# A change to a kernel

A Trainium2 kernel in raw Bass. Each change is traced through the code before it is run; then its result is given, and at the end why.

## The inputs

From the reference program:

~~~python
kernel_name = 'mk_xattn_seq_d2_seqx_r4_306c3e'
~~~

The reference program's inputs, by name, type and shape:

~~~text
x: float32 [128, 128, 256]
ctx_1024: float32 [128, 128, 256]
L0_xattn_ln1_g: float32 [256]
L0_xattn_ln1_b: float32 [256]
L0_xattn_sa_wq: float32 [256, 256]
L0_xattn_sa_bq: float32 [256]
L0_xattn_sa_wk: float32 [256, 256]
L0_xattn_sa_bk: float32 [256]
L0_xattn_sa_wv: float32 [256, 256]
L0_xattn_sa_bv: float32 [256]
L0_xattn_sa_wo: float32 [256, 256]
L0_xattn_sa_bo: float32 [256]
L0_xattn_ln2_g: float32 [256]
L0_xattn_ln2_b: float32 [256]
L0_xattn_ca_wq: float32 [256, 256]
L0_xattn_ca_bq: float32 [256]
L0_xattn_ca_wk: float32 [256, 256]
L0_xattn_ca_bk: float32 [256]
L0_xattn_ca_wv: float32 [256, 256]
L0_xattn_ca_bv: float32 [256]
L0_xattn_ca_wo: float32 [256, 256]
L0_xattn_ca_bo: float32 [256]
L0_xattn_ln3_g: float32 [256]
L0_xattn_ln3_b: float32 [256]
L0_xattn_fc1_w: float32 [256, 1024]
L0_xattn_fc1_b: float32 [1024]
L0_xattn_fc2_w: float32 [1024, 256]
L0_xattn_fc2_b: float32 [256]
L1_xattn_trans_W: float32 [512, 256]
L1_xattn_trans_b: float32 [256]
~~~

## The kernel

This version passes the check below. Parts that the changes do not touch are left out, as marked.

~~~python
from contextlib import ExitStack
import numpy as np
import concourse.bass as bass
from concourse import mybir
F32 = mybir.dt.float32
F32R = mybir.dt.float32r
BF16 = mybir.dt.bfloat16
ALU = mybir.AluOpType
ACT = mybir.ActivationFunctionType
AX_X = mybir.AxisListType.X
P = 128
TILES = 128
E = 256
KC = E // P
H = 16
HD = E // H
FF = 1024
FC = FF // P
G = 4
M = 2
FP = FC // 2
U = 4
FUSE_LAG = 4
EPS = 1e-5
NEG = -3.0e38
def build(nc, d, out_d):
    ctx = ExitStack()
    with ctx:
        def sb(name, shape, dt=F32):
            return ctx.enter_context(nc.sbuf_tensor(name, shape, dt))
        def sem(name):
            return ctx.enter_context(nc.semaphore(name))
# ... lines 33 to 101 left out
        qs = {c: sb(f"qs_{c}", [P, H, 2, HD], F32R) for c in "sc"}
        qt = dict.fromkeys("sc", sb("qt", [P, G, G, P], F32R))
        nm = {c: sb(f"nm_{c}", [P, G, 32], F32R) for c in "sc"}
        mdiag = dict.fromkeys("sc", sb("mdiag", [P, G, P], F32R))
        pt = dict.fromkeys("sc", sb("pt", [P, G, G, P]))
        stage = [pt["s"][:, :, :, :].rearrange("p b g q -> p (b g q)"), rows_in[:, :, :].rearrange("p r n -> p (r n)")]
        ln_brep = x2b_all[:, 0:3 * KC * P].rearrange("p (l k n) -> p l k n", l=3, k=KC)
        osb = {c: sb(f"osb_{c}", [P, G, P]) for c in "sc"}
        rinv = {c: sb(f"rinv_{c}", [P, H]) for c in "sc"}
        att = dict.fromkeys("sc", sb("att", [P, H, HD]))
        at_hi = dict.fromkeys("sc", sb("at_hi", [P, KC, P], F32R))
        at_lo = dict.fromkeys("sc", sb("at_lo", [P, KC, P], F32R))
# ... lines 114 to 121 left out
        sc = ctx.enter_context(nc.psum_tensor("sc", [P, G, 512], F32))
        A0, A1, B0, C0 = [ctx.enter_context(nc.psum_tensor(n, [P, 512], F32)) for n in ("A0", "A1", "B0", "C0")]
        bank_of = {"s": {"q": A0, "m": A1, "pv": A1, "o": B0, "a": B0, "y": B0},
                   "c": {"q": B0, "m": B0, "pv": B0, "o": B0, "a": B0, "y": B0}}
# ... lines 126 to 141 left out
        sc_ = {c: {n: sem(f"s_{c}_{n}") for n in per_chain} for c in "sc"}
        ln_s = [{n: sem(f"s_ln{k}_{n}") for n in ("st", "mv", "var", "rstd", "xhat")} for k in range(3)]
        BIAS_BANKS = [A0, A1, B0, C0, sc[:, 0, :]]
        F1_BANKS = [A0, B0, A1, C0]
        def tile_of(dram, index):
            if isinstance(index, int):
                return dram[index]
            return dram[bass.ds(index, 1), :, :].rearrange("a p n -> p (a n)")
        def n(at, k=1):
            count = U * at[0] + at[1] + k
            return min(count, TILES) if isinstance(count, int) else count
        def need(eng, sm, count):
            if not isinstance(count, int) or count > 0:
                eng.wait_ge(sm, count)
        def lds(at):
            return 16 * (at[0] + at[1] // U + 1)
# ... lines 158 to 163 left out
        def wview(j):
            name, _, _, _, c0, w = wjobs[j]
            k = wshapes[name][0]
            return (stage[j % 2][:, 0:k * w].rearrange("p (k n) -> p k n", k=k),
                    w_hi[name][:, :, c0:c0 + w], w_lo[name][:, :, c0:c0 + w])
        LN_JOBS = [j for j in range(len(wjobs)) if wjobs[j][2] is not None]
        NBC = 12
        N_CST = 16 * (6 + 6 + 1 + 10)
        def live(at):
            return not isinstance(at[0], int) or 0 <= U * at[0] + at[1] < TILES
        def steps(eng, slot):
            for u in range(U):
                slot(0, u)
            with eng.Fori(1, TILES // U - 1) as i:
                for u in range(U):
                    slot(i, u)
            for u in range(U + FUSE_LAG):
                slot(TILES // U - 1 + u // U, u % U)
        def tiles(i, u):
            return (i, u), (i, u - 1), (i, u - 2), (i, u - FUSE_LAG)
        def group(i, u):
            return 2 * i + u // M if u % M == 1 and live((i, u - 2)) else None
        def before(i, u):
            return 2 * i + u // M - 1
        def read_out(j, groups):
            return FC * (groups - 1) + 2 * (j + 1)
        block = ctx.enter_context(nc.Block())
        @block.sync
        def _(sp):
            def row(dst, name):
                sp.dma_start(dst, d[name].partition_broadcast(P)).then_inc(ld_cst, 16)
            for dst, src in ((ident[:, :], d["c_ident"]), (rope_c[:, :], d["c_rope_c"]), (rope_s[:, :], d["c_rope_s"]),
                             (mask_f, d["c_mask"]), (mask_tf, d["c_mask_t"]), (dmask[:, :], d["c_dmask"])):
                sp.dma_start(dst, src).then_inc(ld_cst, 16)
            for k in range(3):
                sp.dma_start(ln_g[:, k, :], d[f"L0_xattn_ln{k + 1}_g"].rearrange("(k p) -> p k", p=P),
                             allow_slow_non_contiguous=True).then_inc(ld_cst, 16)
                sp.dma_start(ln_b[:, k, :], d[f"L0_xattn_ln{k + 1}_b"].rearrange("(k p) -> p k", p=P),
                             allow_slow_non_contiguous=True).then_inc(ld_cst, 16)
            sp.dma_start(bias_f1[:, :], d["L0_xattn_fc1_b"].rearrange("(k p) -> p k", p=P),
                         allow_slow_non_contiguous=True).then_inc(ld_cst, 16)
            for dst, name in ((bias_sqk[:, 0:E], "L0_xattn_sa_bq"), (bias_sqk[:, E:2 * E], "L0_xattn_sa_bk"),
                              (bias_sv[:, :], "L0_xattn_sa_bv"), (bias_so[:, :], "L0_xattn_sa_bo"),
# ... lines 207 to 210 left out
            for j in range(len(wjobs)):
# ... lines 212 to 218 left out
                else:
                    src_ap = d[src]
                sp.dma_start(wview(j)[0], src_ap.rearrange("(k p) n -> p k n", p=P)).then_inc(ld_w[j % 2], 16)
            def load(at):
                if not live(at):
                    return
                r = at[1] % U
                src = at[0] * U + at[1]
                need(sp, ln_s[0]["xhat"], n(at, -3))
                need(sp, sc_["s"]["xres"], n(at, -3))
                sp.dma_start(x_in[r], tile_of(d["x"], src)).then_inc(ld_x[r], 16)
                need(sp, s["trc"], n(at, -3))
                sp.dma_start(c_in[r], tile_of(d["ctx_1024"], src)).then_inc(ld_c[r], 16)
            def slot(i, u):
                load((i, u + 2))
                f = tiles(i, u)[3]
                if live(f):
                    sp.wait_ge(s["fout"], n(f))
                    sp.dma_start(tile_of(out_d, f[0] * U + f[1]), o_out[f[1] % 2][:, :]).then_inc(st_o[f[1] % 2], 16)
# ... lines 238 to 244 left out
        def _(pe):
            pe.wait_ge(st_cst, 1)
            for m, j in enumerate(LN_JOBS):
                pe.wait_ge(ld_w[j % 2], 16 * (j // 2 + 1))
                raw, ln = wview(j)[0], wjobs[j][2]
                if wjobs[j][0] == "f1":
                    for c in range(FC):
                        for k in range(KC):
                            mm = pe.matmul(BIAS_BANKS[m][:, c:c + 1], raw[:, k, c * P:(c + 1) * P], ln_b[:, ln, k:k + 1],
                                           start=(k == 0), stop=(k == KC - 1))
                else:
                    for k in range(KC):
                        mm = pe.matmul(BIAS_BANKS[m][:, 0:E], ln_brep[:, ln, k, :], raw[:, k, :],
                                       start=(k == 0), stop=(k == KC - 1))
                mm.then_inc(st_bmm, 1)
            pe.wait_ge(st_setup, 1)
            def transposes(out, src, count):
                for k in range(count):
                    t = pe.transpose(out[:, k * P:(k + 1) * P], src[:, k * P:(k + 1) * P], ident[:, :])
                return t
            def split3(out, a_hi, a_lo, b_hi, b_lo, k, first, last):
                pe.matmul(out, a_hi, b_hi, start=first, stop=False, skip_group_check=True)
                pe.matmul(out, a_hi, b_lo, start=False, stop=False, skip_group_check=True)
                return pe.matmul(out, a_lo, b_hi, start=False, stop=last, skip_group_check=True)
            def trc(at):
                v = at[1] + 1
                pe.wait_ge(ld_c[at[1] % U], lds(at))
                need(pe, s["kct_hi"], n(at, 0))
                need(pe, s["kct_lo"], n(at, 0))
                if v % M == 0:
                    need(pe, s["gelu"], read_out(0, before(at[0], v)))
                transposes(A0[:, E:2 * E], c_in[at[1] % U], KC).then_inc(s["trc"], 1)
            def trx(at):
                pe.wait_ge(ln_s[0]["xhat"], n(at))
                transposes(A0[:, 0:E], xhat[0][:, :], KC).then_inc(s["trx"], 1)
            def qk(at):
                u = at[1]
                pe.wait_ge(s["xt_hi"], n(at))
                pe.wait_ge(s["xt_lo"], n(at))
                need(pe, sc_["s"]["mdiag"], n(at, 0))
                need(pe, s["skt_hi"], n(at, 0))
                need(pe, s["skt_lo"], n(at, 0))
                for k in range(KC):
                    mm = split3(A1[:, :], xt_hi[:, k, :], xt_lo[:, k, :], w_hi["sqk"][:, k, :],
                                w_lo["sqk"][:, k, :], k, k == 0, k == KC - 1)
                mm.then_inc(s["qk"], 1)
            def vs(at):
                need(pe, s["xc_hi"], n(at, 0))
                need(pe, s["xc_lo"], n(at, 0))
                pe.wait_ge(s["xt_hi"], n(at))
                pe.wait_ge(s["xt_lo"], n(at))
                for k in range(KC):
                    mm = split3(A0[:, 0:E], xt_hi[:, k, :], xt_lo[:, k, :], w_hi["sv"][:, k, :], w_lo["sv"][:, k, :],
                                k, k == 0, False)
                mm.then_inc(s["vs"], 1)
            def vcw(at, alone):
                ch, cl = ct_hi[at[1] % U], ct_lo[at[1] % U]
                pe.wait_ge(s["xc_hi"], n(at))
                pe.wait_ge(s["xc_lo"], n(at))
                for k in range(KC):
                    mm = split3(A0[:, E:2 * E], ch[:, k, :], cl[:, k, :], w_hi["t2"][:, k, :],
                                w_lo["t2"][:, k, :], k, alone and k == 0, k == KC - 1)
                mm.then_inc(s["vcw"], 1)
            def kvc(at):
                ch, cl = ct_hi[at[1] % U], ct_lo[at[1] % U]
                pe.wait_ge(sc_["s"]["osb"], n(at))
                for k in range(KC):
                    mm = split3(A1[:, :], ch[:, k, :], cl[:, k, :], w_hi["ckv"][:, k, :],
                                w_lo["ckv"][:, k, :], k, k == 0, k == KC - 1)
                mm.then_inc(s["kvc"], 1)
            def trq(c, at):
                pe.wait_ge(sc_[c]["qs_hi"], n(at))
                pe.wait_ge(sc_[c]["qs_lo"], n(at))
                if c == "s":
                    pe.wait_ge(s["v_s"], n(at))
                    need(pe, s["cw"], n(at, 0))
                flat = qs[c][:, :, :, :].rearrange("p h s e -> p (h s e)").bitcast(F32)
                transposes(bank_of[c]["q"], flat, G).then_inc(sc_[c]["trq"], 1)
            def trk(at):
                pe.wait_ge(s["kd"], n(at))
                pe.wait_ge(s["tqk"], n(at))
                need(pe, s["tkc"], n(at, 0))
                need(pe, s["v_c"], n(at, 0))
                transposes(A1, kd[:, :, :, :].rearrange("p h s e -> p (h s e)"), G).then_inc(s["trk"], 1)
            def trkc(at):
                pe.wait_ge(s["kcd"], n(at))
                pe.wait_ge(sc_["s"]["qt"], n(at, 2))
                pe.wait_ge(s["cw"], n(at))
                transposes(A0, kcd[:, :, :, :].rearrange("p h s e -> p (h s e)"), G).then_inc(s["trkc"], 1)
            def keys_of(c, at):
                return (skt_hi, skt_lo) if c == "s" else (kct_hi, kct_lo)
            def causal_mask(mask):
                for b in range(G):
                    pe.matmul(sc[:, b, :].rearrange("p (g k) -> p g k", g=G), ident_bf[:, :],
                              mask[:, :].unsqueeze(1).broadcast_to([P, G, P]), start=True, stop=False,
                              skip_group_check=True)
            def scores(c, at):
                kh = keys_of(c, at)[0]
                pe.wait_ge(sc_[c]["qt"], n(at))
                pe.wait_ge(s["skt_hi" if c == "s" else "kct_hi"], n(at))
                if c == "s":
                    need(pe, sc_["c"]["exp"], G * n(at, -1))
                else:
                    pe.wait_ge(sc_["s"]["exp"], G * n(at, 2))
                if c == "s":
                    causal_mask(mask_bf)
                for g in range(G):
                    for b in range(G):
                        mm = pe.matmul(sc[:, g, b * P:(b + 1) * P], qt[c][:, g, b, :], kh[:, g, :],
                                       start=(b == 0 and c == "c"), stop=(b == G - 1), skip_group_check=True)
                    mm.then_inc(sc_[c]["sc"], 1)
            def trm(c, at):
                pe.wait_ge(sc_[c]["nm"], n(at))
                if c == "s":
                    pe.wait_ge(s["skt_hi"], n(at))
                    pe.wait_ge(s["skt_lo"], n(at))
                    if (at[1] + 1) % M == 0:
                        need(pe, s["gelu"], read_out(2, before(at[0], at[1] + 1)))
                else:
                    pe.wait_ge(sc_["c"]["qt"], n(at))
                pe.transpose(bank_of[c]["m"][:, 0:P], nm[c][:, :, :].rearrange("p b g -> p (b g)").bitcast(F32),
                             ident[:, :]).then_inc(sc_[c]["trm"], 1)
            def scores_t(c, at):
                kh, kl = keys_of(c, at)
                pe.wait_ge(s["skt_lo" if c == "s" else "kct_lo"], n(at))
                pe.wait_ge(sc_[c]["mdiag"], n(at))
                for g in range(G):
                    pe.matmul(sc[:, g, :], ones_r[32 * g:32 * g + 32, :],
                              mdiag[c][32 * g:32 * g + 32, :, :].rearrange("p b q -> p (b q)"), start=(c == "c"),
                              stop=False, skip_group_check=True)
                for g in range(G):
                    for kk in (kh, kl):
                        mm = pe.matmul(sc[:, g, :], kk[:, g, :], qt[c][:, g, :, :].rearrange("p b q -> p (b q)"),
                                       start=False, stop=(kk is kl), skip_group_check=True)
                    mm.then_inc(sc_[c]["sct"], 1)
            def pv(c, at):
                if c == "s":
                    pe.wait_ge(s["tqk"], n(at, 2))
                pe.wait_ge(s["v_s" if c == "s" else "v_c"], n(at))
                for g in range(G):
                    pe.wait_ge(sc_[c]["exp"], G * n(at, 0) + g + 1)
                    for b in range(G):
                        mm = pe.matmul(bank_of[c]["pv"][32 * b:32 * b + 32, g * P:(g + 1) * P],
                                       vaug[c][at[1] % 2][:, G * g + b, :], pt[c][:, g, b, :], start=True, stop=True,
                                       skip_group_check=True)
                mm.then_inc(sc_[c]["pv"], 1)
            def tro(c, at):
                pe.wait_ge(sc_[c]["osb"], n(at))
                if c == "s":
                    need(pe, s["h3t_hi"], n(at, 0))
                    need(pe, s["h3t_lo"], n(at, 0))
                    if at[1] % M == 0:
                        need(pe, s["gelu"], read_out(1, before(at[0], at[1] + 2)))
                transposes(bank_of[c]["o"], osb[c][:, :, :].rearrange("p g q -> p (g q)"), G).then_inc(sc_[c]["tro"], 1)
            def tra(c, at):
                pe.wait_ge(sc_[c]["att"], n(at))
                transposes(bank_of[c]["a"], att[c][:, :, :].rearrange("p h e -> p (h e)"), KC)\
                    .then_inc(sc_[c]["tra"], 1)
            def y(c, at):
                pe.wait_ge(sc_[c]["at_hi"], n(at))
                pe.wait_ge(sc_[c]["at_lo"], n(at))
                w = "so" if c == "s" else "co"
                for k in range(KC):
                    mm = split3(bank_of[c]["y"][:, 0:E], at_hi[c][:, k, :], at_lo[c][:, k, :], w_hi[w][:, k, :],
                                w_lo[w][:, k, :], k, k == 0, k == KC - 1)
                mm.then_inc(sc_[c]["y"], 1)
            def trx2(at):
                pe.wait_ge(ln_s[1]["xhat"], n(at))
                transposes(B0, xhat[1][:, :], KC).then_inc(s["trx2"], 1)
            def qc(at):
                pe.wait_ge(s["x2t_hi"], n(at))
                pe.wait_ge(s["x2t_lo"], n(at))
                for k in range(KC):
                    mm = split3(B0[:, 0:E], x2t_hi[:, k, :], x2t_lo[:, k, :], w_hi["cq"][:, k, :],
                                w_lo["cq"][:, k, :], k, k == 0, k == KC - 1)
                mm.then_inc(s["qc"], 1)
            def trx3(at):
                pe.wait_ge(ln_s[2]["xhat"], n(at))
                transposes(B0, xhat[2][:, :], KC).then_inc(s["trx3"], 1)
            def f1(i, u):
                gd, (a, k, m, f) = group(i, u), tiles(i, u)
                if gd is None:
                    return
                pe.wait_ge(s["h3t_hi"], n(m))
# ... lines 429 to 434 left out
                for c in range(FC):
# ... lines 436 to 439 left out
                    if c % 2:
                        mm.then_inc(s["f1"], 1)
            def f2(at):
                j = at[1] % M
                gd = 2 * at[0] + at[1] // M + 1
                pe.wait_ge(s["hid_hi"], FP * gd)
                pe.wait_ge(s["hid_lo"], FP * gd)
                need(pe, s["fpre"], n(at, 0))
                for c in range(FC):
                    mm = split3(C0[:, 0:E], hid_hi[:, c, j * P:(j + 1) * P], hid_lo[:, c, j * P:(j + 1) * P],
                                w_hi["f2"][:, c, :], w_lo["f2"][:, c, :], c, c == 0, c == FC - 1)
                mm.then_inc(s["f2"], 1)
            def trf(at):
                pe.wait_ge(s["x3"], n(at))
                transposes(C0, x3[:, :], KC).then_inc(s["trf"], 1)
            def fs(at):
                pe.wait_ge(s["x3t_hi"], n(at))
                pe.wait_ge(s["x3t_lo"], n(at))
                ch, cl = ct_hi[at[1] % U], ct_lo[at[1] % U]
                for k in range(KC):
                    mm = split3(C0[:, 0:P], x3t_hi[:, k, :], x3t_lo[:, k, :], ch[:, k, :], cl[:, k, :],
                                k, k == 0, k == KC - 1)
                mm.then_inc(s["fs"], 1)
            def trfa(at):
                pe.wait_ge(s["fatt"], n(at))
                pe.transpose(C0[:, 0:P], fatt[:, :], ident[:, :]).then_inc(s["trfa"], 1)
            def fy(at):
                pe.wait_ge(s["fatt_t"], n(at))
                pe.wait_ge(s["cw"], n(at))
                pe.matmul(C0[:, 0:E], fatt_t[:, :], cw[at[1] % U][:, :], start=True, stop=False, skip_group_check=True)
                for k in range(KC):
                    mm = split3(C0[:, 0:E], x3t_hi[:, k, :], x3t_lo[:, k, :], w_hi["t1"][:, k, :],
                                w_lo["t1"][:, k, :], k, False, k == KC - 1)
                mm.then_inc(s["fy"], 1)
            def slot(i, u):
                a, k, m, f = tiles(i, u)
                A, K, X, F = live(a), live(k), live(m), live(f)
                if K: trc(k)
                if A: trx(a)
                if X: tro("s", m)
                if K: trm("s", k)
                if K: causal_mask(mask_t_bf)
                if X: tra("s", m)
                if K: scores_t("s", k)
                if X: y("s", m)
                if A: qk(a)
                if X: trx2(m)
                if F: f2(f)
                if X: qc(m)
                if K: pv("s", k)
                if F: trf(f)
                if A: vs(a)
                if K: vcw(k, not A)
                if X: trq("c", m)
                if K: kvc(k)
                if F: fs(f)
                if X: scores("c", m)
                if A: trk(a)
                if F: trfa(f)
                if X: trm("c", m)
                if A: trq("s", a)
                if X: scores_t("c", m)
                if X: pv("c", m)
                if F: fy(f)
                if X: tro("c", m)
                if X: tra("c", m)
                if K: trkc(k)
                if X: y("c", m)
                if A: scores("s", a)
                if X: trx3(m)
                f1(i, u)
            steps(pe, slot)
        @block.vector
        def _(dve):
            def sub(out, a, hi, signal):
                dve.tensor_tensor(out, a, hi.bitcast(F32), ALU.subtract).then_inc(signal, 1)
            dve.memset(qt["s"][:, :, :, :].bitcast(F32), 0.0)
            dve.memset(nm["s"][:, :, :].bitcast(F32), 0.0)
            dve.memset(nm["c"][:, :, :].bitcast(F32), 0.0)
            for v in (vaug["s"][0], *vaug["c"]):
                dve.memset(v[:, :, HD:2 * HD], 1.0)
            dve.memset(mhalf[:, :], -0.5)
            dve.memset(eps_t[:, :], EPS)
            dve.memset(ones_f[:, :], 1.0).then_inc(st_ones, 1)
# ... lines 524 to 531 left out
            for j, (name, _, ln, scale, c0, w) in enumerate(wjobs):
                st, hi, lo = wview(j)
                dve.wait_ge(ld_w[j % 2], 16 * (j // 2 + 1))
                if ln is not None:
                    m = LN_JOBS.index(j)
                    dve.wait_ge(st_bmm, m + 1)
                    dst = {"sqk": bias_sqk[:, c0:c0 + E], "sv": bias_sv[:, :], "cq": bias_cq[:, :],
                           "f1": bias_f1[:, :]}[name]
                    nb = FC if name == "f1" else E
                    dve.tensor_tensor(dst, BIAS_BANKS[m][:, 0:nb], dst, ALU.add).then_inc(st_badd, 1)
                    dve.wait_ge(st_badd, m + 1)
                    if scale != 1.0:
                        dve.tensor_scalar(dst, dst, scale, None, ALU.mult)
                    for k in range(KC):
                        last = dve.tensor_scalar(st[:, k, :], st[:, k, :], ln_g[:, ln, k:k + 1], scale,
                                                 ALU.mult, ALU.mult)
                    last.then_inc(st_scaled, 1)
                    dve.wait_ge(st_scaled, m + 1)
                dve.tensor_copy(hi, st).then_inc(st_hi, 1)
                dve.wait_ge(st_hi, j + 1)
                dve.tensor_tensor(lo, st, hi.bitcast(F32), ALU.subtract).then_inc(st_split, 1)
            dve.drain().then_inc(st_setup, 1)
            def layernorm(k, src, at):
                q = ln_s[k]
                dve.bn_stats(bst[k][:, :], src).then_inc(q["st"], 1)
                dve.wait_ge(q["st"], n(at))
                dve.tensor_copy(dtick[:, :], eps_t[:, :])
                dve.bn_aggr(bmv[k][:, :], bst[k][:, :]).then_inc(q["mv"], 1)
                dve.wait_ge(q["rstd"], n(at))
                dve.tensor_scalar(xhat[k][:, :], src, bmv[k][:, 0:1], rstd[k][:, 0:1], ALU.subtract, ALU.mult)\
                    .then_inc(q["xhat"], 1)
            def ln1(at):
                if not live(at):
                    return
                dve.wait_ge(ld_x[at[1] % U], lds(at))
                need(dve, s["trx"], n(at, 0))
                layernorm(0, x_in[at[1] % U], at)
            def xt_lo_(at):
                dve.wait_ge(s["xt_hi"], n(at))
                need(dve, s["xc_hi"], n(at, 0))
                need(dve, s["vs"], n(at, 0))
                sub(xt_lo[:, :, :], A0[:, 0:E].rearrange("p (k q) -> p k q", q=P), xt_hi[:, :, :], s["xt_lo"])
            def ct_lo_(at):
                u = at[1]
                dve.wait_ge(s["xc_hi"], n(at))
                dve.wait_ge(s["xt_hi"], n(at, 2))
                need(dve, s["fs"], n(at, -3))
                sub(ct_lo[u % U][:, :, :], A0[:, E:2 * E].rearrange("p (k q) -> p k q", q=P), ct_hi[u % U][:, :, :],
                    s["xc_lo"])
            def rotate(out2, src, sig, width):
                v = src.rearrange("p (h s e) -> p h s e", s=2, e=HD // 2)
                o = out2.rearrange("p (h s e) -> p h s e", s=2, e=HD // 2)
                nh = width // HD
                for half in range(2):
                    w = dve.tensor_tensor(o[:, :, half, :], v[:, :, 1 - half, :],
                                          rope_s[:, half * 8:half * 8 + 8].unsqueeze(1).broadcast_to([P, nh, 8]),
                                          ALU.mult)
                w.then_inc(sig, 1)
            def bias_add(at, out, bank, bias, ready, signal, used=(), count=0):
                dve.wait_ge(ready, n(at))
                for q in used:
                    need(dve, q, count)
                dve.tensor_tensor(out, bank, bias, ALU.add).then_inc(signal, 1)
            def rope(at, t, out, width, sig_t, sig_a, sig_b, sig_o, rsin_used, count):
                dve.wait_ge(sig_t, n(at))
                need(dve, rsin_used, count)
                rotate(rsin[:, 0:width], t[:, :], sig_b, width)
                dve.wait_ge(sig_b, n(at))
                dve.wait_ge(sig_a, n(at))
                dve.tensor_tensor(out[:, :], out[:, :], rsin[:, 0:width], ALU.add).then_inc(sig_o, 1)
            def v_s(at):
                need(dve, sc_["s"]["pv"], n(at, 0))
                dve.wait_ge(s["vs"], n(at))
                need(dve, s["vcw"], n(at, 0))
                dve.tensor_tensor(vaug["s"][at[1] % 2][:, :, 0:HD], A0[:, 0:E].rearrange("p (h e) -> p h e", e=HD),
                                  bias_sv[:, :].rearrange("p (h e) -> p h e", e=HD), ALU.add).then_inc(s["v_s"], 1)
            def v_c(at):
                need(dve, sc_["c"]["pv"], n(at, -1))
                dve.wait_ge(s["kvc"], n(at))
                dve.tensor_tensor(vaug["c"][at[1] % 2][:, :, 0:HD], A1[:, E:2 * E].rearrange("p (h e) -> p h e", e=HD),
                                  bias_ckv[:, E:2 * E].rearrange("p (h e) -> p h e", e=HD), ALU.add)\
                    .then_inc(s["v_c"], 1)
            def qs_lo(c, at):
                dve.wait_ge(sc_[c]["qs_hi"], n(at))
                src = (qkf[:, 0:E] if c == "s" else qcf[:, :]).rearrange("p (h e) -> p h e", e=HD)
                sub(qs[c][:, :, 1, :], src, qs[c][:, :, 0, :], sc_[c]["qs_lo"])
            def skt_lo_(at):
                dve.wait_ge(s["skt_hi"], n(at))
                sub(skt_lo[:, :, :], A1[:, :].rearrange("p (k q) -> p k q", q=P), skt_hi[:, :, :], s["skt_lo"])
            def kct_lo_(at):
                dve.wait_ge(s["kct_hi"], n(at))
                sub(kct_lo[:, :, :], A0[:, :].rearrange("p (k q) -> p k q", q=P), kct_hi[:, :, :], s["kct_lo"])
            def maxima(c, at):
                for half in (slice(0, 2), slice(2, 4)):
                    dve.wait_ge(sc_[c]["sc"], G * n(at, 0) + half.stop)
                    w = dve.tensor_reduce(nm[c][:, half, 0:G], sc[:, half, :].rearrange("p g (b k) -> p g b k", b=G),
                                          AX_X, ALU.max, negate=True)
                w.then_inc(sc_[c]["nm"], 1)
            def mdiag_(c, at):
                dve.wait_ge(sc_[c]["trm"], n(at))
                dve.tensor_tensor(mdiag[c][:, :, :], bank_of[c]["m"][:, 0:P].unsqueeze(1).broadcast_to([P, G, P]),
                                  dmask[:, :].unsqueeze(2).broadcast_to([P, G, P]), ALU.mult)\
                    .then_inc(sc_[c]["mdiag"], 1)
            def normalise(c, at):
                bank = bank_of[c]["o"][:, :].rearrange("p (h s) -> p h s", s=2 * HD)
                dve.wait_ge(sc_[c]["tro"], n(at))
                dve.reciprocal(rinv[c][:, :], bank[:, :, HD]).then_inc(sc_[c]["rinv"], 1)
                dve.wait_ge(sc_[c]["rinv"], n(at))
                dve.tensor_tensor(att[c][:, :, :], bank[:, :, 0:HD],
                                  rinv[c][:, :].unsqueeze(2).broadcast_to([P, H, HD]), ALU.mult)\
                    .then_inc(sc_[c]["att"], 1)
            def at_lo_(c, at):
                dve.wait_ge(sc_[c]["at_hi"], n(at))
                sub(at_lo[c][:, :, :], bank_of[c]["a"][:, 0:E].rearrange("p (k q) -> p k q", k=KC), at_hi[c][:, :, :],
                    sc_[c]["at_lo"])
            def residual(c, at):
                dst = x1 if c == "s" else x2
                dve.wait_ge(sc_[c]["xres"], n(at))
                dve.wait_ge(sc_[c]["y"], n(at))
                nxt = s["x2b"] if c == "c" else sc_["c"]["xres"]
                need(dve, nxt, n(at, 0))
                dve.tensor_tensor(dst[:, :], bank_of[c]["y"][:, 0:E], xres[c][at[1] % 2][:, :], ALU.add)\
                    .then_inc(sc_[c]["x"], 1)
                dve.wait_ge(sc_[c]["x"], n(at))
                layernorm(1 if c == "s" else 2, dst[:, :], at)
            def x2t_lo_(at):
                dve.wait_ge(s["x2t_hi"], n(at))
                sub(x2t_lo[:, :, :], B0[:, 0:E].rearrange("p (k q) -> p k q", k=KC), x2t_hi[:, :, :], s["x2t_lo"])
            def h3t_lo_(at):
                j = at[1] % M
                dve.wait_ge(s["h3t_hi"], n(at))
                sub(h3t_lo[:, :, j * P:(j + 1) * P], B0[:, 0:E].rearrange("p (k q) -> p k q", k=KC),
                    h3t_hi[:, :, j * P:(j + 1) * P], s["h3t_lo"])
            def hid_lo_(i, u):
                gd = group(i, u)
                if gd is None:
                    return
                for c in range(FP):
                    dve.wait_ge(s["hid_hi"], FP * (gd - 1) + c + 1)
                    sub(hid_lo[:, 2 * c:2 * c + 2, :], hid[c % 2][:, :, :], hid_hi[:, 2 * c:2 * c + 2, :], s["hid_lo"])
            def x3_(at):
                dve.wait_ge(s["f2"], n(at))
                dve.wait_ge(s["x2b"], n(at))
                need(dve, s["fout"], n(at, 0))
                dve.tensor_tensor(x3[:, :], C0[:, 0:E], x2b[at[1] % U][:, :], ALU.add).then_inc(s["x3"], 1)
            def x3t_lo_(at):
                dve.wait_ge(s["x3t_hi"], n(at))
                sub(x3t_lo[:, :, :], C0[:, 0:E].rearrange("p (k q) -> p k q", k=KC), x3t_hi[:, :, :], s["x3t_lo"])
            def fmax_(at):
                dve.wait_ge(s["fs"], n(at))
                dve.tensor_reduce(fmax[:, :], C0[:, 0:P], AX_X, ALU.max, negate=True).then_inc(s["fmax"], 1)
            def fatt_(at):
                dve.wait_ge(s["fexp"], n(at))
                dve.reciprocal(frec[:, :], fsum[:, :]).then_inc(s["frec"], 1)
                dve.wait_ge(s["frec"], n(at))
                dve.tensor_scalar(fatt[:, :], fexp[:, :], frec[:, 0:1], None, ALU.mult).then_inc(s["fatt"], 1)
            def fpre_(at):
                dve.wait_ge(s["fy"], n(at))
                need(dve, s["fout"], n(at, 0))
                dve.tensor_tensor(fpre[:, :], C0[:, 0:E], bias_t[:, :], ALU.add).then_inc(s["fpre"], 1)
            def slot(i, u):
                a, k, m, f = tiles(i, u)
                A, K, X, F = live(a), live(k), live(m), live(f)
                if X: normalise("s", m)
                if A: xt_lo_(a)
                if K: ct_lo_(k)
                if K: mdiag_("s", k)
                if X: at_lo_("s", m)
                if X: residual("s", m)
                if A: bias_add(a, tqk[:, :], A1[:, :], bias_sqk[:, :], s["qk"], s["tqk"])
                if X: x2t_lo_(m)
                if A: rope(a, tqk, qkf, 2 * E, s["tqk"], s["r1"], s["r2"], s["qkf"], s["kcf"], n(a, -1))
                if F: x3_(f)
                if X: bias_add(m, tqc[:, :], B0[:, 0:E], bias_cq[:, :], s["qc"], s["tqc"], (s["r1k"], s["r2k"]), n(m))
                if X: rope(m, tqc, qcf, E, s["tqc"], s["r1q"], s["r2q"], s["qcf"], s["qkf"], n(m, 3))
                if X: qs_lo("c", m)
                if A: v_s(a)
                if A: qs_lo("s", a)
                if F: x3t_lo_(f)
                if K: bias_add(k, tkc[:, :], A1[:, 0:E], bias_ckv[:, 0:E], s["kvc"], s["tkc"], (s["r1q"], s["r2q"]), n(k, 0))
                if K: v_c(k)
                if K: rope(k, tkc, kcf, E, s["tkc"], s["r1k"], s["r2k"], s["kcf"], s["qcf"], n(k, 0))
                if F: fmax_(f)
                if F: fatt_(f)
                if X: maxima("c", m)
                if A: skt_lo_(a)
                if X: mdiag_("c", m)
                ln1((i, u + 1))
                if F: fpre_(f)
                if X: normalise("c", m)
                if X: at_lo_("c", m)
                if K: kct_lo_(k)
                if X: residual("c", m)
                if X: h3t_lo_(m)
                if A: maxima("s", a)
                hid_lo_(i, u)
            ln1((0, 0))
            steps(dve, slot)
        @block.scalar
        def _(act):
            act.wait_ge(st_setup, 1)
            def copy(out, src, signal):
                act.copy(out, src).then_inc(signal, 1)
            def xt_hi_(at):
                act.wait_ge(s["trx"], n(at))
                need(act, s["trc"], n(at, 0))
                need(act, s["vs"], n(at, 0))
                copy(xt_hi[:, :, :], A0[:, 0:E].rearrange("p (k q) -> p k q", q=P), s["xt_hi"])
            def ct_hi_(at):
                act.wait_ge(s["trc"], n(at))
                act.wait_ge(s["trx"], n(at, 2))
                need(act, s["fs"], n(at, -3))
                copy(ct_hi[at[1] % U][:, :, :], A0[:, E:2 * E].rearrange("p (k q) -> p k q", q=P), s["xc_hi"])
            def qs_hi(c, at):
                act.wait_ge(s["qkf" if c == "s" else "qcf"], n(at))
                need(act, sc_[c]["trq"], n(at, 0))
                src = (qkf[:, 0:E] if c == "s" else qcf[:, :]).rearrange("p (h e) -> p h e", e=HD)
                copy(qs[c][:, :, 0, :], src, sc_[c]["qs_hi"])
            def twice(dst, src, at, ready, used, signal):
                act.wait_ge(ready, n(at))
                need(act, used, n(at, 0))
                v = src.rearrange("p (h e) -> p h e", e=HD).unsqueeze(2).broadcast_to([P, H, 2, HD])
                copy(dst[:, :, :, :], v, signal)
            def qt_(c, at):
                act.wait_ge(sc_[c]["trq"], n(at))
                if c == "s":
                    need(act, sc_["c"]["sct"], G * n(at, -1))
                else:
                    act.wait_ge(sc_["s"]["sct"], G * n(at, 2))
                for b in range(G):
                    part = slice(32 * b, 32 * b + 32)
                    w = act.copy(qt[c][part, :, b, :], bank_of[c]["q"][part, :].rearrange("p (g q) -> p g q", q=P))
                w.then_inc(sc_[c]["qt"], 1)
            def skt_hi_(at):
                act.wait_ge(s["trk"], n(at))
                need(act, sc_["s"]["sct"], G * n(at, 0))
                copy(skt_hi[:, :, :], A1[:, :].rearrange("p (k q) -> p k q", q=P), s["skt_hi"])
            def kct_hi_(at):
                act.wait_ge(s["trkc"], n(at))
                need(act, sc_["c"]["sct"], G * n(at, 0))
                copy(kct_hi[:, :, :], A0[:, :].rearrange("p (k q) -> p k q", q=P), s["kct_hi"])
            def cw_(at):
                act.wait_ge(s["vcw"], n(at))
                act.wait_ge(s["v_s"], n(at, 2))
                need(act, s["fy"], n(at, -3))
                copy(cw[at[1] % U][:, :], A0[:, E:2 * E], s["cw"])
            def exps(c, at):
                if c == "s":
                    need(act, sc_["c"]["pv"], n(at, -1))
                else:
                    act.wait_ge(sc_["s"]["pv"], n(at, 2))
                for g in range(G):
                    act.wait_ge(sc_[c]["sct"], G * n(at, 0) + g + 1)
                    act.activation(pt[c][:, g, :, :].rearrange("p b q -> p (b q)"), sc[:, g, :], ACT.Exp)\
                       .then_inc(sc_[c]["exp"], 1)
            def osb_(c, at):
                act.wait_ge(sc_[c]["pv"], n(at))
                copy(osb[c][:, :, :].rearrange("p g q -> p (g q)"), bank_of[c]["pv"][:, :], sc_[c]["osb"])
            def at_hi_(c, at):
                act.wait_ge(sc_[c]["tra"], n(at))
                copy(at_hi[c][:, :, :], bank_of[c]["a"][:, 0:E].rearrange("p (k q) -> p k q", k=KC), sc_[c]["at_hi"])
            def x2t_hi_(at):
                act.wait_ge(s["trx2"], n(at))
                copy(x2t_hi[:, :, :], B0[:, 0:E].rearrange("p (k q) -> p k q", k=KC), s["x2t_hi"])
            def h3t_hi_(at):
                j = at[1] % M
                act.wait_ge(s["trx3"], n(at))
                if j == 0:
                    need(act, s["f1"], FP * (2 * at[0] + at[1] // M))
                copy(h3t_hi[:, :, j * P:(j + 1) * P], B0[:, 0:E].rearrange("p (k q) -> p k q", k=KC), s["h3t_hi"])
            def gelus(i, u):
                gd = group(i, u)
                if gd is None:
                    return
                for c in range(FC):
                    m = FP * (gd - 1) + c // 2 + 1
                    act.wait_ge(s["f1"], m)
                    need(act, s["hid_lo"], m - 2)
                    act.activation(hid[c // 2 % 2][:, c % 2, :], F1_BANKS[c // 2][:, c % 2 * M * P:(c % 2 + 1) * M * P],
                                   ACT.Gelu_apprx_tanh, bias=bias_f1[:, c:c + 1]).then_inc(s["gelu"], 1)
            def x3t_hi_(at):
                act.wait_ge(s["trf"], n(at))
                copy(x3t_hi[:, :, :], C0[:, 0:E].rearrange("p (k q) -> p k q", k=KC), s["x3t_hi"])
            def fexp_(at):
                act.wait_ge(s["fmax"], n(at))
                act.activation(fexp[:, :], C0[:, 0:P], ACT.Exp, bias=fmax[:, 0:1], accum_out=fsum[:, :])\
                   .then_inc(s["fexp"], 1)
            def fatt_t_(at):
                act.wait_ge(s["trfa"], n(at))
                copy(fatt_t[:, :], C0[:, 0:P], s["fatt_t"])
            def ftan_(at):
                act.wait_ge(s["fpre"], n(at))
                act.activation(fpre[:, :], fpre[:, :], ACT.Tanh).then_inc(s["ftan"], 1)
            def slot(i, u):
                a, k, m, f = tiles(i, u)
                A, K, X, F = live(a), live(k), live(m), live(f)
                if A: xt_hi_(a)
                if K: ct_hi_(k)
                if X: at_hi_("s", m)
                if K: exps("s", k)
                if X: x2t_hi_(m)
                if X: qs_hi("c", m)
                if K: osb_("s", k)
                if F: x3t_hi_(f)
                if A: qs_hi("s", a)
                if A: twice(kd, qkf[:, E:2 * E], a, s["qkf"], s["trk"], s["kd"])
                if X: qt_("c", m)
                if K: cw_(k)
                if F: fexp_(f)
                if K: twice(kcd, kcf[:, :], k, s["kcf"], s["trkc"], s["kcd"])
                if A: skt_hi_(a)
                if F: fatt_t_(f)
                if X: exps("c", m)
                if X: osb_("c", m)
                if A: qt_("s", a)
                if K: kct_hi_(k)
                if X: at_hi_("c", m)
                if F: ftan_(f)
                if X: h3t_hi_(m)
                gelus(i, u)
            steps(act, slot)
        @block.gpsimd
        def _(pool):
            pool.wait_ge(st_setup, 1)
            def cosines(at, out, t, width, ready, signal, used, used2):
                pool.wait_ge(ready, n(at))
                need(pool, used, n(at, 0))
                if used2:
                    need(pool, used2, n(at, 0))
                nh = width // HD
                pool.tensor_tensor(out[:, :].rearrange("p (h e) -> p h e", e=HD),
                                   t[:, :].rearrange("p (h e) -> p h e", e=HD),
                                   rope_c[:, :].unsqueeze(1).broadcast_to([P, nh, HD]), ALU.mult).then_inc(signal, 1)
            def rstd_(k, at):
                if not live(at):
                    return
                q = ln_s[k]
                pool.wait_ge(q["mv"], n(at))
                pool.tensor_tensor(rstd[k][:, :], bmv[k][:, 1:2], eps_t[:, :], ALU.add).then_inc(q["var"], 1)
                pool.wait_ge(q["var"], n(at))
                pool.tensor_tensor(rstd[k][:, :], rstd[k][:, :], mhalf[:, :], ALU.pow).then_inc(q["rstd"], 1)
            def xres_s(at):
                if not live(at):
                    return
                pool.wait_ge(ld_x[at[1] % U], lds(at))
                need(pool, sc_["s"]["x"], n(at, -1))
                pool.tensor_tensor(xres["s"][at[1] % 2][:, :], x_in[at[1] % U], bias_so[:, :], ALU.add)\
                    .then_inc(sc_["s"]["xres"], 1)
            def xres_c(at):
                pool.wait_ge(sc_["s"]["x"], n(at))
                need(pool, sc_["c"]["x"], n(at, 0))
                pool.tensor_tensor(xres["c"][at[1] % 2][:, :], x1[:, :], bias_co[:, :], ALU.add)\
                    .then_inc(sc_["c"]["xres"], 1)
            def x2b_(at):
                pool.wait_ge(sc_["c"]["x"], n(at))
                need(pool, s["x3"], n(at, -1))
                pool.tensor_tensor(x2b[at[1] % U][:, :], x2[:, :], bias_f2[:, :], ALU.add).then_inc(s["x2b"], 1)
            def hid_hi_(i, u):
                gd = group(i, u)
                if gd is None:
                    return
                need(pool, s["f2"], n((i, u - FUSE_LAG)))
                for c in range(FP):
                    pool.wait_ge(s["gelu"], FC * (gd - 1) + 2 * c + 2)
                    pool.tensor_tensor(hid_hi[:, 2 * c:2 * c + 2, :], hid[c % 2][:, :, :],
                                       ones_f[:, :].unsqueeze(1).broadcast_to([P, 2, M * P]), ALU.mult).then_inc(s["hid_hi"], 1)
            def fout_(at):
                pool.wait_ge(s["ftan"], n(at))
                need(pool, st_o[at[1] % 2], 16 * (2 * at[0] + at[1] // 2))
                pool.tensor_tensor(o_out[at[1] % 2][:, :], fpre[:, :], x3[:, :], ALU.add).then_inc(s["fout"], 1)
            def slot(i, u):
                a, k, m, f = tiles(i, u)
                A, K, X, F = live(a), live(k), live(m), live(f)
                if X: rstd_(1, m)
                if X: xres_c(m)
                if A: cosines(a, qkf, tqk, 2 * E, s["tqk"], s["r1"], sc_["s"]["qs_lo"], s["kd"])
                if X: cosines(m, qcf, tqc, E, s["tqc"], s["r1q"], sc_["c"]["qs_lo"], None)
                if K: cosines(k, kcf, tkc, E, s["tkc"], s["r1k"], s["kcd"], None)
                if K: xres_s(k)
                rstd_(0, (i, u + 1))
# ... lines 912 to 917 left out
def shape_constants():
# ... lines 919 to 923 left out
    return {
        "c_ident": np.eye(P, dtype=f),
        "c_rope_c": np.concatenate([cos, cos], 1),
        "c_rope_s": np.concatenate([-sin, sin], 1),
        "c_mask": np.where(p[None, :] <= p[:, None], 0.0, NEG).astype(f),
        "c_mask_t": np.where(p[None, :] >= p[:, None], 0.0, NEG).astype(f),
        "c_dmask": (p[:, None] % 32 == np.arange(G)[None, :]).astype(f),
    }
def kernel(**inputs):
    import concourse.bacc as bacc
    from concourse.bass_utils import run_bass_kernel_spmd
    nc = bacc.Bacc("TRN2", target_bir_lowering=False, num_devices=1)
    arrays, d = {}, {}
    for name, a in {**inputs, **shape_constants()}.items():
        arrays[f"in_{name}"] = np.ascontiguousarray(a)
        d[name] = nc.dram_tensor(f"in_{name}", arrays[f"in_{name}"].shape, F32, kind="ExternalInput").ap()
    out_d = nc.dram_tensor("out_0", (TILES, P, E), F32, kind="ExternalOutput").ap()
    build(nc, d, out_d)
    return run_bass_kernel_spmd(nc, [arrays], core_ids=[0]).results[0]["out_0"]
~~~

## The check

Each version is built for the chip and then run in the instruction-level simulator with its race detector on. The run must end, and the outputs must be finite and agree with the reference within bounds. A version can fail by a data race, a semaphore race, a deadlock, NaN or inf, wrong values, a read of memory that it has not written, or a refusal by the build. The simulator fills memory that was never written with NaN and refuses most reads of bytes that still belong to an earlier tile. The race detector takes semaphore waits and drains, with what follows from them, as order. Queue order serves between TensorE's matmuls and transposes, except in the row-tile case below; on another engine it does not order a compute instruction's write after an earlier compute instruction's read, whatever the distance. It also counts as data races, when nothing orders them, two engines on one PSUM bank and 32-partition quadrant, reads included; two matmuls from different row tiles of one tiling mode into one bank and quadrant; and two Pool instructions in which different Q7 cores both read or both write the same 16 partitions, the cores being counted from each operand's start partition. A wait on an engine's compute instruction covers its earlier compute instructions. Most reads of SBUF or PSUM bytes last written under another tensor's name are refused, padding included.

## Change 1, to the kernel above

~~~diff
--- before.py
+++ after.py
@@ -354,7 +354,7 @@
                                        start=(b == 0 and c == "c"), stop=(b == G - 1), skip_group_check=True)
                     mm.then_inc(sc_[c]["sc"], 1)
             def trm(c, at):
-                pe.wait_ge(sc_[c]["nm"], n(at))
+                pe.wait_ge(sc_[c]["nm"], G * n(at))
                 if c == "s":
                     pe.wait_ge(s["skt_hi"], n(at))
                     pe.wait_ge(s["skt_lo"], n(at))
@@ -483,22 +483,22 @@
                 if K: scores_t("s", k)
                 if X: y("s", m)
                 if A: qk(a)
-                if X: trx2(m)
-                if F: f2(f)
-                if X: qc(m)
-                if K: pv("s", k)
-                if F: trf(f)
                 if A: vs(a)
                 if K: vcw(k, not A)
+                if X: trx2(m)
+                if K: pv("s", k)
+                if X: qc(m)
+                if F: f2(f)
                 if X: trq("c", m)
+                if F: trf(f)
                 if K: kvc(k)
-                if F: fs(f)
                 if X: scores("c", m)
                 if A: trk(a)
-                if F: trfa(f)
+                if F: fs(f)
                 if X: trm("c", m)
                 if A: trq("s", a)
                 if X: scores_t("c", m)
+                if F: trfa(f)
                 if X: pv("c", m)
                 if F: fy(f)
                 if X: tro("c", m)
@@ -551,12 +551,14 @@
                 dve.wait_ge(st_hi, j + 1)
                 dve.tensor_tensor(lo, st, hi.bitcast(F32), ALU.subtract).then_inc(st_split, 1)
             dve.drain().then_inc(st_setup, 1)
-            def layernorm(k, src, at):
+            def layernorm(k, src, at, meanwhile=None):
                 q = ln_s[k]
                 dve.bn_stats(bst[k][:, :], src).then_inc(q["st"], 1)
                 dve.wait_ge(q["st"], n(at))
                 dve.tensor_copy(dtick[:, :], eps_t[:, :])
                 dve.bn_aggr(bmv[k][:, :], bst[k][:, :]).then_inc(q["mv"], 1)
+                if meanwhile:
+                    maxima("s", meanwhile, (0,))
                 dve.wait_ge(q["rstd"], n(at))
                 dve.tensor_scalar(xhat[k][:, :], src, bmv[k][:, 0:1], rstd[k][:, 0:1], ALU.subtract, ALU.mult)\
                     .then_inc(q["xhat"], 1)
@@ -621,12 +623,11 @@
             def kct_lo_(at):
                 dve.wait_ge(s["kct_hi"], n(at))
                 sub(kct_lo[:, :, :], A0[:, :].rearrange("p (k q) -> p k q", q=P), kct_hi[:, :, :], s["kct_lo"])
-            def maxima(c, at):
-                for half in (slice(0, 2), slice(2, 4)):
-                    dve.wait_ge(sc_[c]["sc"], G * n(at, 0) + half.stop)
-                    w = dve.tensor_reduce(nm[c][:, half, 0:G], sc[:, half, :].rearrange("p g (b k) -> p g b k", b=G),
-                                          AX_X, ALU.max, negate=True)
-                w.then_inc(sc_[c]["nm"], 1)
+            def maxima(c, at, groups):
+                for g in groups:
+                    dve.wait_ge(sc_[c]["sc"], G * n(at, 0) + g + 1)
+                    dve.tensor_reduce(nm[c][:, g, 0:G], sc[:, g, :].rearrange("p (b k) -> p b k", b=G),
+                                      AX_X, ALU.max, negate=True).then_inc(sc_[c]["nm"], 1)
             def mdiag_(c, at):
                 dve.wait_ge(sc_[c]["trm"], n(at))
                 dve.tensor_tensor(mdiag[c][:, :, :], bank_of[c]["m"][:, 0:P].unsqueeze(1).broadcast_to([P, G, P]),
@@ -640,11 +641,15 @@
                 dve.tensor_tensor(att[c][:, :, :], bank[:, :, 0:HD],
                                   rinv[c][:, :].unsqueeze(2).broadcast_to([P, H, HD]), ALU.mult)\
                     .then_inc(sc_[c]["att"], 1)
+            def at_hi_(c, at):
+                dve.wait_ge(sc_[c]["tra"], n(at))
+                dve.tensor_copy(at_hi[c][:, :, :], bank_of[c]["a"][:, 0:E].rearrange("p (k q) -> p k q", k=KC))\
+                    .then_inc(sc_[c]["at_hi"], 1)
             def at_lo_(c, at):
                 dve.wait_ge(sc_[c]["at_hi"], n(at))
                 sub(at_lo[c][:, :, :], bank_of[c]["a"][:, 0:E].rearrange("p (k q) -> p k q", k=KC), at_hi[c][:, :, :],
                     sc_[c]["at_lo"])
-            def residual(c, at):
+            def residual(c, at, meanwhile=None):
                 dst = x1 if c == "s" else x2
                 dve.wait_ge(sc_[c]["xres"], n(at))
                 dve.wait_ge(sc_[c]["y"], n(at))
@@ -653,7 +658,7 @@
                 dve.tensor_tensor(dst[:, :], bank_of[c]["y"][:, 0:E], xres[c][at[1] % 2][:, :], ALU.add)\
                     .then_inc(sc_[c]["x"], 1)
                 dve.wait_ge(sc_[c]["x"], n(at))
-                layernorm(1 if c == "s" else 2, dst[:, :], at)
+                layernorm(1 if c == "s" else 2, dst[:, :], at, meanwhile)
             def x2t_lo_(at):
                 dve.wait_ge(s["x2t_hi"], n(at))
                 sub(x2t_lo[:, :, :], B0[:, 0:E].rearrange("p (k q) -> p k q", k=KC), x2t_hi[:, :, :], s["x2t_lo"])
@@ -701,29 +706,31 @@
                 if A: bias_add(a, tqk[:, :], A1[:, :], bias_sqk[:, :], s["qk"], s["tqk"])
                 if X: x2t_lo_(m)
                 if A: rope(a, tqk, qkf, 2 * E, s["tqk"], s["r1"], s["r2"], s["qkf"], s["kcf"], n(a, -1))
-                if F: x3_(f)
+                if A: v_s(a)
                 if X: bias_add(m, tqc[:, :], B0[:, 0:E], bias_cq[:, :], s["qc"], s["tqc"], (s["r1k"], s["r2k"]), n(m))
                 if X: rope(m, tqc, qcf, E, s["tqc"], s["r1q"], s["r2q"], s["qcf"], s["qkf"], n(m, 3))
                 if X: qs_lo("c", m)
-                if A: v_s(a)
+                if F: x3_(f)
                 if A: qs_lo("s", a)
                 if F: x3t_lo_(f)
                 if K: bias_add(k, tkc[:, :], A1[:, 0:E], bias_ckv[:, 0:E], s["kvc"], s["tkc"], (s["r1q"], s["r2q"]), n(k, 0))
                 if K: v_c(k)
+                if X: maxima("c", m, range(G))
+                if A: skt_lo_(a)
+                if X: mdiag_("c", m)
                 if K: rope(k, tkc, kcf, E, s["tkc"], s["r1k"], s["r2k"], s["kcf"], s["qcf"], n(k, 0))
                 if F: fmax_(f)
                 if F: fatt_(f)
-                if X: maxima("c", m)
-                if A: skt_lo_(a)
-                if X: mdiag_("c", m)
                 ln1((i, u + 1))
                 if F: fpre_(f)
                 if X: normalise("c", m)
+                if X: at_hi_("c", m)
                 if X: at_lo_("c", m)
                 if K: kct_lo_(k)
-                if X: residual("c", m)
+                if X: residual("c", m, a if A else None)
+                if A: maxima("s", a, (1,) if X else (0, 1))
                 if X: h3t_lo_(m)
-                if A: maxima("s", a)
+                if A: maxima("s", a, (2, 3))
                 hid_lo_(i, u)
             ln1((0, 0))
             steps(dve, slot)
@@ -830,22 +837,21 @@
                 if X: at_hi_("s", m)
                 if K: exps("s", k)
                 if X: x2t_hi_(m)
+                if K: osb_("s", k)
+                if A: qs_hi("s", a)
+                if K: cw_(k)
                 if X: qs_hi("c", m)
-                if K: osb_("s", k)
-                if F: x3t_hi_(f)
-                if A: qs_hi("s", a)
                 if A: twice(kd, qkf[:, E:2 * E], a, s["qkf"], s["trk"], s["kd"])
                 if X: qt_("c", m)
-                if K: cw_(k)
-                if F: fexp_(f)
+                if F: x3t_hi_(f)
                 if K: twice(kcd, kcf[:, :], k, s["kcf"], s["trkc"], s["kcd"])
                 if A: skt_hi_(a)
+                if F: fexp_(f)
+                if X: exps("c", m)
                 if F: fatt_t_(f)
-                if X: exps("c", m)
                 if X: osb_("c", m)
                 if A: qt_("s", a)
                 if K: kct_hi_(k)
-                if X: at_hi_("c", m)
                 if F: ftan_(f)
                 if X: h3t_hi_(m)
                 gelus(i, u)
~~~

### Trace

1. The hunks, in order.
 - PE `trm`: the wait on `sc_[c]["nm"]` goes from `n(at)` to `G * n(at)`.
 - PE `slot`: `vs`, `vcw` move ahead of `trx2` (bank A0); `pv("s")` moves ahead of `qc`; `f2`, `trf`, `fs`, `trfa` move later (bank C0).
 - DVE `layernorm`/`residual`: a `meanwhile` argument runs `maxima("s", meanwhile, (0,))` between `bn_aggr` and the `rstd` wait.
 - DVE `maxima`: one reduce per group, each incrementing `nm`; reads one bank of `sc`, writes `nm[c][:, g, 0:G]`.
 - DVE `at_hi_`: new copy from B0 into `at_hi["c"]`, signalling `at_hi`.
 - DVE `slot`: `v_s` moves up, `x3_` down; `maxima("c")`, `skt_lo_(a)`, `mdiag_("c")` move ahead of the `kcf` rope; `at_hi_("c")` is added; `maxima("s")` is split.
 - ACT `slot`: `osb_("s")`, `qs_hi("s")`, `cw_` move up; `qs_hi("c")`, `x3t_hi_`, `fexp_`, `fatt_t_` move down; `at_hi_("c")` is removed.

2. `nm` counts. Each tile now gives four increments, one from each `tensor_reduce(...).then_inc(sc_[c]["nm"], 1)`. The wait for tile 0 is 4, for tile 1 is 8, for tile 127 is 512. With X live the groups for "s" are (0,), (1,), (2, 3); without it (0, 1), (2, 3). Both make four. For "c", `range(G)` makes four. The only printed wait on `nm` is in `trm`, so the counts agree.

3. Shapes of the new reduce. `sc[:, g, :]` is [128, 512], viewed as [128, 4, 128]; reduced over the last axis it gives [128, 4], the shape of `nm[c][:, g, 0:G]`. The wait `G * n(at, 0) + g + 1` is 1 to 4 for tile 0, which matches one `sc` increment per group in `scores`. DVE reading bank g while PE writes bank g+1 is a different PSUM bank, which the Trainium skill's PSUM page allows.

4. Does the new `at_hi_` on DVE lose an order? It waits `tra` and signals `at_hi`; `at_lo_` waits `at_hi` and `y` waits both. It writes `at_hi`, an F32R buffer, from B0. The previous chain's readers of this shared buffer are `at_lo_("s", m)` and `y("s", m)`; `y` waits `at_lo`, and DVE has already waited `sc_["s"]["y"]` in `residual("s", m)`. That closes the overwrite.

5. Earlier `vs` and `vcw`, slot (0, 1), with a = (0, 1), k = (0, 0). `vs(a)` waits `xc_hi`, `xc_lo` ≥ 1 and `xt_hi`, `xt_lo` ≥ 2, so the readers of A0 are finished. `v_s(a)` on DVE needs `vcw` ≥ 1 before it reads A0, so `vcw(k)` is complete. `cw_(k)` waits `v_s` ≥ 2, so ACT does not meet DVE in A0. These lines close the bank question at this slot.

6. Do the reordered ACT and DVE streams still make progress? The first slot, (0, 0), has only A live. DVE goes `xt_lo_`, `bias_add`, rope into `qkf`, `v_s`, `qs_lo`, `skt_lo_`, `ln1` for the next tile, then the maxima. ACT goes `xt_hi_`, `qs_hi`, `twice(kd)`, `skt_hi_`, `qt_`. Here `skt_hi_` needs `trk` = 1, which needs `kd` and `tqk`, both available; `tkc` and `v_c` at count 0 are skipped. Neither stream needs a later item of the other, so slot (0, 0) goes through. `kcf` is still 0, since K was not live.

7. Slot (0, 1): a = (0, 1), k = (0, 0), X and F dead. The DVE order is now: `xt_lo_(a)`, `ct_lo_(k)`, `mdiag_("s", k)`, `bias_add` to `tqk`, rope to `qkf`, `v_s(a)`, `qs_lo("s", a)`, `bias_add` to `tkc`, `v_c(k)`, `skt_lo_(a)`, then `rope(k, tkc, kcf, ...)`.
 The ACT order is: `xt_hi_(a)`, `ct_hi_(k)`, `exps("s", k)`, `osb_("s", k)`, `qs_hi("s", a)`, `cw_(k)`, `twice(kd ...)`, `twice(kcd, kcf[:, :], k, s["kcf"], ...)`, then `skt_hi_(a)`.

8. Can `skt_lo_(a)` proceed? It begins `dve.wait_ge(s["skt_hi"], n(at))`, which is `skt_hi` ≥ 2. The second increment comes from `skt_hi_(a)` on ACT, behind `twice(kcd ...)`. That one begins `act.wait_ge(ready, n(at))` with `ready = s["kcf"]`, so `kcf` ≥ 1.
 The increment of `kcf` is the last line of `rope`: `dve.tensor_tensor(out[:, :], out[:, :], rsin[:, 0:width], ALU.add).then_inc(sig_o, 1)`, with `sig_o = s["kcf"]`. It sits on DVE after `skt_lo_(a)`. The GpSimd `cosines` writes the `kcf` buffer but signals `r1k`, not `kcf`.
 So DVE waits for ACT's `skt_hi` and ACT waits for DVE's `kcf`: a closed cycle.

9. Could a queue pass over the blocked wait? The Trainium skill's tensor-engine page gives ScalarE and VectorE strict FIFO queues; only TensorE pulls weight loads forward. An instruction behind the unmet wait therefore does not run. Before the change the rope to `kcf` preceded `skt_lo_`, so ACT could reach `skt_hi_`; the move of `skt_lo_` removed that. The later slots all have the same two orders while A and K are live.

10. What do the other engines do there? PE passes `kvc(k)` (`osb` ready), `trk(a)` (`kd`, `tqk`, `tkc`, `v_c` ready) and `trq("s", a)`, then stops in `trkc(k)` on `kcd` ≥ 1. GpSimd finishes the `r1k` cosine and later runs out of DVE results. None of the printed lines there increments `kcf` or `skt_hi`. Part of the GpSimd `slot` is left out, but the two signals have their producers in the printed DVE and ACT code.

11. Remaining places, briefly. `meanwhile` has X live, first at slot (0, 2), so it is not reached. The moved C0 work for f starts at slot (1, 0), also not reached. No unordered access was found in the first two slots.

12. Weighing: the cycle at slot (0, 1) depends only on queue order, so it is met on every schedule, before any of the later reorderings run. The forecast is a deadlock: DVE in `skt_lo_((0, 1))` on `skt_hi` ≥ 2, ACT in `twice(kcd)` on `kcf` ≥ 1.

Verdict before the run: it deadlocks (chance of passing: 2 in 100).

### Result

The version deadlocked.

~~~text
DeadlockException: Deadlock detected!
simulate(): machine quiescent with 14 timeline(s) still parked — deadlock:
  Core 0: ACT waits for DVE, DVE waits for ACT.
  The program has branches, so an instruction said to be still to come may never run.
  Core 0: ACT is stuck at I-6184 (TensorCopy, kernel.py:741): s_kcf (Sem138) is 0 and must be >= 1. DVE I-4420 (TensorTensor, kernel.py:603) would add 1, but comes 4 instructions after I-4414, where DVE is stuck; 11 more instructions would add to it.
  Core 0: DVE is stuck at I-4414 (TensorTensor, kernel.py:515): s_skt_hi (Sem145) i
~~~

## Trying a fix

Step 8 found this fault. ACT I-6184 is `twice(kcd, ...)`, holding at `s_kcf` 0, needed 1; DVE I-4414 is `skt_lo_`, holding on `s_skt_hi`, where the message is cut. DVE I-4420 is the final add of the `kcf` rope. Running `skt_hi_(a)` before `twice(kcd, ...)` keeps the new DVE order.

~~~diff
--- before.py
+++ after.py
@@ -845,6 +845,6 @@
                 if X: qt_("c", m)
                 if F: x3t_hi_(f)
+                if A: skt_hi_(a)
                 if K: twice(kcd, kcf[:, :], k, s["kcf"], s["trkc"], s["kcd"])
-                if A: skt_hi_(a)
                 if F: fexp_(f)
                 if X: exps("c", m)
~~~

`skt_hi_` needs `trk`, whose waits on `kd`, `tqk`, `tkc` and `v_c` come from earlier items of ACT and DVE. DVE then passes `skt_lo_`, finishes the rope and frees `twice(kcd, ...)`; `trkc` follows on PE. No count changes. With X and F live, `mdiag_`, `fexp_` and `exps` also follow in a consistent order. The remaining risk is a race in the later slots that the deadlock hid, or a wait in the left-out Pool lines; passing is likely. Chance of passing: 85 in 100.

The patched version passed the check.

The pass confirms that the cycle between `skt_hi` and `kcf` is gone and that the later slots, which the deadlock had hidden, hold in this check; the patched version was not run on a chip. The patch cures the fault by swapping two ACT calls, with no wait added. It gives up the `kcd` copy's place ahead of `skt_hi_(a)`. Moving the rope back before `skt_lo_(a)` on DVE would also open the cycle, but takes back part of the change.

## Why change 1 failed

A wait can be met only if nothing ahead of its signaller, on the signaller's own in-order queue, waits, directly or through other engines, for something behind that wait. The rule comes from the code's waits and each queue's order: the Trainium skill's TensorE page gives ACT and DVE strict FIFO queues, so a chip would hang too (not run). Before the change, the rope stood ahead of `skt_lo_(a)` on DVE, which protected these lines.

The trace in hindsight. Step 8 decided it, with the queue orders of step 7 and the FIFO rule of step 9; all three hold. The message names no slot, but `s_kcf` at 0 with 1 needed makes `n(k)` equal to 1, so k is (0, 0) and the slot is (0, 1). Step 10 relied on the partly omitted GpSimd `slot` only to say that no other producer is printed; the message names a DVE instruction as the one that would add to `s_kcf`. Step 11 left the C0 moves and the `meanwhile` path untraced because the hang comes first; the patched version leaves those lines as they were and passed, so they hold no fault that the check sees.

To carry over. When instructions are reordered on one engine's in-order queue, take each wait that now stands ahead of a signal it used to follow, pair it with the instruction that signals it, and check that nothing ahead of that signaller on its own queue waits, directly or through other engines, for something now behind the wait. Trace the first slot in which each further tile becomes live; here the second tile, k, was enough.
